# A change to a kernel

A Trainium2 kernel in raw Bass. Each change is traced through the code before it is run; then its result is given, and at the end why.

## The inputs

From the reference program:

~~~python
kernel_name = 'mk_perceiver_d2_seqx_r4_2c201e'
~~~

The reference program's inputs, by name, type and shape:

~~~text
x: float32 [1, 128, 256]
ctx_768: float32 [1, 12544, 192]
L0_xattn_Wq: float32 [256, 512]
L0_xattn_Wk: float32 [192, 512]
L0_xattn_Wv: float32 [192, 512]
L0_xattn_Wo: float32 [512, 256]
L0_xattn_bo: float32 [256]
L0_attn_Wq: float32 [256, 256]
L0_attn_Wk: float32 [256, 256]
L0_attn_Wv: float32 [256, 256]
L0_attn_Wo: float32 [256, 256]
L0_ffn_router_w: float32 [256, 16]
L0_ffn_router_b: float32 [16]
L0_ffn_w_gate: float32 [16, 256, 352]
L0_ffn_w_up: float32 [16, 256, 352]
L0_ffn_w_down: float32 [16, 352, 256]
L0_ffn_sw_gate: float32 [256, 352]
L0_ffn_sw_up: float32 [256, 352]
L0_ffn_sw_down: float32 [352, 256]
L1_xattn_Wq: float32 [256, 256]
L1_xattn_bq: float32 [256]
L1_xattn_Wk: float32 [192, 256]
L1_xattn_bk: float32 [256]
L1_xattn_Wv: float32 [192, 256]
L1_xattn_bv: float32 [256]
L1_xattn_Wo: float32 [256, 256]
L1_xattn_bo: float32 [256]
L1_attn_Wq: float32 [256, 256]
L1_attn_bq: float32 [256]
L1_attn_Wk: float32 [256, 256]
L1_attn_bk: float32 [256]
L1_attn_Wv: float32 [256, 256]
L1_attn_bv: float32 [256]
L1_attn_Wo: float32 [256, 256]
L1_attn_bo: float32 [256]
L1_attn_g1: float32 [256]
L1_attn_be1: float32 [256]
L1_attn_W1: float32 [256, 1024]
L1_attn_b1: float32 [1024]
L1_attn_W2: float32 [1024, 256]
L1_attn_b2: float32 [256]
L1_attn_g2: float32 [256]
L1_attn_be2: float32 [256]
L1_ffn_Wr: float32 [256, 8]
L1_ffn_W1: float32 [8, 256, 1024]
L1_ffn_b1: float32 [8, 1024]
L1_ffn_W2: float32 [8, 1024, 256]
L1_ffn_b2: float32 [8, 256]
~~~

## The kernel

This version passes the check below. Parts that the changes do not touch are left out, as marked.

~~~python
from contextlib import ExitStack
import numpy as np
import concourse.bass as bass
from concourse import mybir
F32 = mybir.dt.float32
F32R = mybir.dt.float32r
U32 = mybir.dt.uint32
BF16 = mybir.dt.bfloat16
ALU = mybir.AluOpType
ACT = mybir.ActivationFunctionType
AX = mybir.AxisListType.X
P = 128
D = 256
DK = 2
C = 192
CB = C - P
S = 12544
TILES = S // P
GT = 2
GROUPS = TILES // GT
GK = GT * P
RAW = 2 * GK
UNITS = 4
HEADS = (8, 16)
HD = (64, 16)
SLOTS = 2
F0 = 352
F0T = 3
E0 = 16
CAP = 20
W0 = 4 * F0T * P + F0T * D
# ... lines 32 to 38 stand in the diff
    inner = HEADS[layer] * HD[layer]
    nb = inner // P
    at, o = {}, 0
    for name, n in ((("wq", DK * inner), ("wk", nb * QS)) if layer == 0 else
                    (("wq", DK * 512), ("wka", D), ("wkb", D), ("bk", D), ("bv", D), ("bq", UNITS))) + (
                    ("wva", inner), ("wvb", inner), ("wo", nb * D), ("bo", D)):
        at[name] = o
        o += n
    return at, o
# ... lines 48 to 61 stand in the diff
        names = {}
        def sem(name):
            if name not in names:
                names[name] = stack.enter_context(nc.semaphore(name))
            return names[name]
        ps = stack.enter_context(nc.psum_tensor("ps", [P, 8, 512], F32))
        raw = [sb(f"raw{s}", [P, RAW]) for s in range(SLOTS)]
        t_ha = [sb(f"t_ha{s}", [P, GK], F32R) for s in range(SLOTS)]
        t_la = [sb(f"t_la{s}", [P, GK], F32R) for s in range(SLOTS)]
        t_b = [sb(f"t_b{s}", [P, GK], F32R) for s in range(SLOTS)]
        t_e = [sb(f"t_e{s}", [CB + 2, GK], F32R) for s in range(SLOTS)]
        q_ha = sb("q_ha", [P, 2048], F32R)
# ... lines 74 to 80 stand in the diff
        wide = sb("wide", [P, W1])
        run = wide[:, 0:2048]
        scr = wide[:, 2048:4096]
        half16 = scr.bitcast(BF16)
        ring = sb("ring", [P, 4 * W0])
        wa = sb("wa", [P, XQ0W])
        wx1 = sb("wx1", [P, XQ1W])
        cst = sb("cst", [P, CONSTW])
        wlb = sb("wlb", [P, LBW])
# ... lines 90 to 92 left out
        wv_lb = sb("wv_lb", [CB, 512], F32R)
# ... lines 94 to 96 left out
        wk_he = sb("wk_he", [CB + 2, D], F32R)
        wk_le = sb("wk_le", [CB + 2, D], F32R)
        v_sb = [sb(f"v_sb{i}", [P, 512]) for i in range(2)]
        ones = sb("ones", [P, CB])
        x = sb("x", [P, D])
        xn = sb("xn", [P, D])
        xt = sb("xt", [P, D])
        ya = sb("ya", [P, D])
        yb = sb("yb", [P, D])
        qt = sb("qt", [P, 512])
        stat = sb("stat", [P, 8, 12])
        sm = sb("sm", [P, 256])
        idx = sb("idx", [P, 8], U32)
        b2 = sb("b2", [E1, D])
# ... lines 111 to 116 stand in the diff
        kv_sb = run
        q_all = probs[:, 2048:4096]
        block = stack.enter_context(nc.Block())
        UNITS1 = (1, 2)
        DEPTH1 = (4, 2)
        BACK1 = (4, 1)
        def tile_buffer(layer, slot, j):
            return 2 * slot + j if layer == 0 else j
        def front_bank(layer, q):
# ... lines 126 to 128 left out
        def unit_halves(tile, odd, rows=slice(0, CB)):
# ... lines 130 to 132 left out
            def link(ins):
                count[0] += 1
                ins.then_inc(sem(name), 1)
                eng.wait_ge(sem(name), count[0])
# ... lines 137 to 150 left out
        def _(sp):
            sp.dma_start(x[:], x_in).then_inc(sem("x_loaded"), 16)
            sp.dma_start(cst[:], const_in).then_inc(sem("const_loaded"), 16)
            wk0 = XQ0["wk"]
            sp.dma_start(wa[:, 0:wk0], xq0_in[:, 0:wk0]).then_inc(sem("wq0_loaded"), 16)
            sp.dma_start(wa[:, wk0:XQ0W], xq0_in[:, wk0:XQ0W]).then_inc(sem("xq0_loaded"), 16)
            def load(layer, g, slot, first):
                if not first:
                    sp.wait_ge(sem(f"hi{layer}"), g - 1)
                sp.dma_start(raw[slot][:], ctx_in[g]).then_inc(sem(f"ctx{slot}"), 16)
            def load_all(g, slot, first):
                if not first:
                    sp.wait_ge(sem("split0"), g - 1)
                sp.dma_start(raw[slot][:], ctx_in[g]).then_inc(sem(f"ctx{slot}"), 16)
            def store_kv(g, slot):
                sp.wait_ge(sem("staged"), 2 * g + 2)
                at = slot * 1024
                sp.dma_start(v_mem[g], stage[:, at:at + 512]).then_inc(sem(f"kv_out{slot}"), 16)
                sp.dma_start(k_mem[g], stage[:, at + 512:at + 1024]).then_inc(sem(f"kv_out{slot}"), 16)
            def load_kv(g, slot, first):
                at = slot * 1024
                if not first:
                    sp.wait_ge(sem("kk"), g - 1)
                sp.dma_start(kv_sb[:, at + 512:at + 1024], k_mem[g]).then_inc(sem(f"k_in{slot}"), 16)
                if not first:
                    sp.wait_ge(sem("v_sb1"), (g - 1) * GT)
                sp.dma_start(kv_sb[:, at:at + 512], v_mem[g]).then_inc(sem(f"v_in{slot}"), 16)
            def max_row(layer):
                sp.wait_ge(sem("max_t"), layer + 1)
                sp.dma_start(scr[CB:CB + 1, 0:HEADS[layer] * P], m_t[0:HEADS[layer], :]).then_inc(sem("max_row"), 16)
# ... lines 181 to 211 left out
            sp.wait_ge(sem("result"), 1)
# ... lines 213 to 215 left out
        def _(pool):
            def load0(e, slot):
                pool.dma_start(ring[:, slot * W0:(slot + 1) * W0], ex0_in[e]).then_inc(sem(f"ring{slot}"), 16)
            one = ones[:, 0:1].to_broadcast([P, GK])
            def round_hi(g, slot, first):
# ... lines 221 to 223 left out
                pool.tensor_tensor(t_e[slot][0:CB, :], raw[slot][0:CB, GK:2 * GK], one[0:CB], ALU.mult)
                pool.tensor_tensor(t_ha[slot][:], raw[slot][:, 0:GK], one, ALU.mult).then_inc(sem("hi0"), 1)
            def split_all(g, slot, first):
# ... lines 227 to 229 left out
                r = raw[slot]
                pool.tensor_tensor(t_e[slot][0:CB, :], r[0:CB, GK:2 * GK], one[0:CB], ALU.mult)
                pool.tensor_tensor(t_ha[slot][:], r[:, 0:GK], one, ALU.mult)
                pool.tensor_tensor(t_b[slot][:], r[:, GK:2 * GK], one, ALU.mult).then_inc(sem("part1"), 1)
# ... lines 234 to 237 left out
                pool.tensor_tensor(t_b[slot][CB:P, :], r[CB:P, GK:2 * GK], t_b[slot][CB:P, :].bitcast(F32),
                                   ALU.subtract).then_inc(sem("hi1"), 1)
                pool.wait_ge(sem("hi1"), g + 1)
            pool.wait_ge(sem("ones"), 1)
            groups(pool, round_hi)
            pool.wait_ge(sem("shift"), 1)
            pool.dma_start(wlb[:, 0:2048], la_in).then_inc(sem("la_loaded"), 16)
            pool.dma_start(wx1[:], xq1_in).then_inc(sem("xq1_loaded"), 16)
            pool.dma_start(b2[:], b2_in).then_inc(sem("b2_loaded"), 16)
            for e in range(4):
# ... lines 248 to 253 stand in the diff
                for k in range(4):
                    pool.wait_ge(sem("down0"), 4 * i + k + 1)
                    load0(4 * i + k + 4, k)
            pool.wait_ge(sem("down0"), 13)
            load0(16, 0)
            pool.wait_ge(sem("split0"), GROUPS)
            pool.wait_ge(sem("pv0"), 2 * TILES)
            groups(pool, split_all)
            pool.wait_ge(sem("lanes"), 2)
            for s in range(SLOTS):
# ... lines 264 to 278 stand in the diff
                act.wait_ge(sem("var"), n + 1)
                act.activation(stat[:, n, 9:10], stat[:, n, 8:9], ACT.Sqrt).then_inc(sem("std"), 1)
            def keep_half(layer, t, q, first):
                units, depth = UNITS1[layer], DEPTH1[layer]
                if not first:
                    act.wait_ge(sem(f"run{layer}"), t - depth + 1)
                for u in range(units):
                    act.wait_ge(sem(f"s1b_{layer}"), t * units + u + 1)
                    c = (q * units + u) * 512
                    act.copy(half16[:, c:c + 512], ps[:, back_bank(layer, q) + u, :]).then_inc(sem(f"half{layer}"), 1)
            def exps(layer, t, j, first):
                units = HEADS[layer] // 4
                if layer == 0:
# ... lines 292 to 294 left out
                    act.copy(v_sb[j][:], ps[:, v_bank[j], :]).then_inc(sem("v_sb0"), 1)
                    if not first:
                        act.wait_ge(sem("lsum"), t - 1)
                for u in range(units):
# ... lines 299 to 302 left out
                    act.activation(probs[:, j * 2048 + u * 512:j * 2048 + (u + 1) * 512], ps[:, s_bank[layer][u], :],
                                   ACT.Exp).then_inc(sem(f"exp{layer}"), 1)
            def keep_keys(g, slot, first):
# ... lines 306 to 308 left out
                act.copy(ke[slot][:, 0:512], ps[:, 6, :]).then_inc(sem("keys1"), 1)
# ... lines 310 to 356 left out
            act.activation(sm[:, 16:32], sm[:, 0:16], ACT.Exp).then_inc(sem("prob_r"), 1)
            def silu(e, par):
# ... lines 359 to 361 left out
                act.activation(probs[:, par * 1024:par * 1024 + 384], ps[:, par, 0:384], ACT.Silu)\
# ... lines 363 to 371 left out
            act.activation(raw[1][:, 0:512], raw[1][:, 0:512], ACT.Exp).then_inc(sem("elu_exp"), 1)
            act.wait_ge(sem("norm_in"), 1)
            act.activation(sm[:, 32:64], sm[:, 0:32], ACT.Sqrt).then_inc(sem("norm_out"), 1)
            root(5)
            act.wait_ge(sem("ff_up"), 1)
            for m in range(F1T):
                last = act.activation(raw[m // 4][:, (m % 4) * P:(m % 4 + 1) * P],
                                      ps[:, m // 4, (m % 4) * P:(m % 4 + 1) * P], ACT.Gelu,
                                      bias=wlb[:, LB["b1"] + m:LB["b1"] + m + 1])
            last.then_inc(sem("ff_hid"), 1)
            root(6)
# ... lines 383 to 398 stand in the diff
                for _ in range(n):
                    pe.matmul(ps[:, bank, 0:P], ident, ident, start=True, stop=True)
            def turn_x(n, k, src, fill=10):
                keep_warm(fill)
                pe.wait_ge(sem("xn"), n + 1)
                pe.transpose(ps[:, 7, 0:128], src[:, 0:128], ident)
                pe.transpose(ps[:, 7, 128:256], src[:, 128:256], ident).then_inc(sem("xt_psum"), 1)
                keep_warm(2)
                pe.wait_ge(sem("xt"), k + 1)
            def mm(o, l, r, k, n, **more):
                return pe.matmul(o, l, r, start=(k == 0), stop=(k == n - 1), **more)
            def fold():
                pe.wait_ge(sem("wq0_loaded"), 16)
                inner = HEADS[0] * HD[0]
                for b in range(4):
                    for k in range(DK):
                        c = XQ0["wq"] + k * inner + b * P
                        last = mm(ps[:, 0, b * P:(b + 1) * P], wa[:, c:c + P], xt[:, k * P:(k + 1) * P], k, DK)
# ... lines 417 to 419 left out
                for c in range(2):
                    for part, (o, m) in enumerate(((0, P), (P, P), (2 * P, CB + 1))):
                        for b in range(2 * c, 2 * c + 2):
                            last = mm(ps[0:m, 1 + 3 * c + part, (b % 2) * 256:(b % 2) * 256 + 256],
                                      wa[:, XQ0["wk"] + b * QS + o:XQ0["wk"] + b * QS + o + m],
# ... lines 425 to 427 left out
            def queries1():
                pe.wait_ge(sem("xq1_loaded"), 16)
                for u in range(UNITS):
                    for k in range(DK):
                        c = XQ1["wq"] + k * 512 + u * P
                        last = mm(ps[:, 0, u * P:(u + 1) * P], wx1[:, c:c + P], xt[:, k * P:(k + 1) * P], k, DK)
                last.then_inc(sem("q_psum"), 1)
            def keys1(g, slot, first):
# ... lines 436 to 439 left out
                for b in range(2):
# ... lines 441 to 446 left out
                    last = mm(o, wk_le[:, ws], t_e[slot][:], 4, 5)
                last.then_inc(sem("k1"), 1)
            def values1(g, slot, first):
                if not first:
                    pe.wait_ge(sem("staged"), 2 * g)
                for j in range(GT):
                    ks = slice(j * P, (j + 1) * P)
# ... lines 454 to 460 left out
            def cross(layer):
# ... lines 462 to 468 left out
                def scores1(g, slot, first, after=False):
# ... lines 470 to 476 left out
                    for j in range(GT):
                        t = g * GT + j
                        q = tile_buffer(layer, slot, j)
                        ks = slice(j * P, (j + 1) * P)
                        fresh = first and t < depth
                        for n in range(2 * units):
                            cs = slice(n * 512, (n + 1) * 512)
                            if n >= units:
                                u = n - units
                                o = ps[:, back_bank(layer, q) + u, :]
                                if not (first and t < BACK1[layer]):
                                    pe.wait_ge(sem(f"half{layer}"), (t - BACK1[layer]) * units + u + 1)
# ... lines 489 to 501 left out
                            elif n == units - 1:
# ... lines 503 to 515 left out
                def turn_lanes(heads, bank):
                    for n, h in enumerate(heads):
                        last = pe.transpose(ps[:, bank + n // 4, (n % 4) * P:(n % 4 + 1) * P],
                                            run[:, h * P:(h + 1) * P], ident)
# ... lines 520 to 524 left out
                keep_warm((4, 8)[layer], 5)
                pe.wait_ge(sem("max_q"), layer + 1)
                pe.transpose(ps[0:heads, 4, 0:P], sm[:, 0:heads], ident).then_inc(sem("max_psum"), 1)
                def values(t, j, slot, skip):
                    if not skip:
                        pe.wait_ge(sem("v_sb0"), t - 1)
                    ks = slice(j * P, (j + 1) * P)
                    o = ps[:, v_bank[j], :]
                    mm(o, t_ha[slot][:, ks], wv_ha[:], 0, 5)
                    mm(o, t_ha[slot][:, ks], wv_la[:], 1, 5)
                    mm(o, t_la[slot][:, ks], wv_ha[:], 2, 5)
                    mm(o, t_b[slot][:, ks], wv_hb[:], 3, 5)
                    mm(o, t_b[slot][0:CB, ks], wv_lb[:], 4, 5).then_inc(sem("v_psum0"), 1)
                def scores2(t, j, slot, u, skip):
                    n = t * units2 + u
                    if not skip:
                        pe.wait_ge(sem(f"exp{layer}"), n + 1 - units2)
                    ks = slice(j * P, (j + 1) * P)
                    cs = slice(u * 512, (u + 1) * 512)
                    o = ps[:, s_bank[layer][u], :]
                    if layer == 0:
                        mm(o, t_ha[slot][:, ks], q_ha[:, cs], 0, 5)
                        mm(o, t_ha[slot][:, ks], q_la[:, cs], 1, 5)
                        mm(o, t_la[slot][:, ks], q_ha[:, cs], 2, 5)
# ... lines 549 to 562 stand in the diff
                    if u == 0:
                        pe.wait_ge(sem(f"v_sb{layer}"), t + 1)
                    for k in range(4):
                        h = 4 * u + k
                        e = probs[:, j * 2048 + h * P:j * 2048 + (h + 1) * P]
                        if layer == 0:
                            last = pe.matmul(ps[64 * (k % 2):64 * (k % 2) + 64, 4, (h // 2) * P:(h // 2 + 1) * P],
                                             v_sb[j][:, h * 64:(h + 1) * 64], e,
                                             start=(start and h < 2), stop=stop, skip_group_check=True)
                        else:
                            last = pe.matmul(ps[32 * k:32 * k + 32, 4, u * P:(u + 1) * P], v_sb[j][:, h * 32:(h + 1) * 32],
                                             e, start=(start and u == 0), stop=stop, skip_group_check=True)
# ... lines 575 to 590 left out
                keep_warm((4, 12)[layer], 5)
# ... lines 592 to 606 left out
            for h in range(8):
                last = pe.matmul(ps[64 * (h % 2):64 * (h % 2) + 64, h // 2, 0:P], ones[:],
                                 run[:, h * P:(h + 1) * P], start=True, stop=True, skip_group_check=True)
# ... lines 610 to 648 left out
            def project(n, src, w, at):
# ... lines 650 to 652 left out
                pe.transpose(ps[:, 7, 128:256], src[:, 128:256], ident).then_inc(sem("head_t_psum"), 1)
# ... lines 654 to 663 left out
            def up0(e, slot, par):
                first = isinstance(e, int)
                pe.wait_ge(sem(f"ring{slot}"), 16 * (e // 4 + 1) if first else 4 * (e - slot) + 16)
# ... lines 667 to 686 left out
            pe.matmul(ps[:, 6, 32:32 + E0], cst[:, CONST["before"]:CONST["before"] + P], sm[:, 64:64 + E0],
                      start=True, stop=True).then_inc(sem("rank"), 1)
# ... lines 689 to 698 left out
            for u in range(4):
                last = pe.transpose(ps[:, 5, u * P:(u + 1) * P], qt[:, u * P:(u + 1) * P], ident)
            last.then_inc(sem("o_t"), 1)
            project(1, yb, wx1, XQ1["wo"])
            turn_x(4, 4, xn)
            pe.wait_ge(sem("lb_loaded"), 16)
            for i, name in enumerate(("wq", "wk", "wv")):
                for k in range(DK):
                    last = mm(ps[:, i // 2, (i % 2) * D:(i % 2) * D + D], xt[:, k * P:(k + 1) * P],
                              wlb[:, LB[name] + k * D:LB[name] + (k + 1) * D], k, DK)
            last.then_inc(sem("qkv_psum"), 1)
            keep_warm(26)
            pe.wait_ge(sem("unit_qk"), 1)
            for b in range(2):
                mm(ps[:, 2, b * P:(b + 1) * P], qt[:, D + b * P:D + (b + 1) * P], ya[:, b * P:(b + 1) * P], 0, 1)
            for b in range(2):
                last = pe.transpose(ps[:, 3, b * P:(b + 1) * P], qt[:, b * P:(b + 1) * P], ident)
            last.then_inc(sem("kv_psum"), 1)
            keep_warm(4, 7)
            pe.wait_ge(sem("kv"), 1)
            for b in range(2):
                last = mm(ps[:, 4, b * P:(b + 1) * P], raw[0][:, b * P:(b + 1) * P], raw[0][:, D + b * P:D + (b + 1) * P], 0, 1)
            last.then_inc(sem("lin_psum"), 1)
            keep_warm(2, 7)
            pe.wait_ge(sem("lin"), 1)
            for b in range(2):
                last = mm(ps[:, 5, 0:D], yb[:, b * P:(b + 1) * P], wlb[:, LB["wo"] + b * D:LB["wo"] + (b + 1) * D], b, 2)
            last.then_inc(sem("y"), 1)
            turn_x(5, 5, ya, fill=14)
            pe.wait_ge(sem("ff_loaded"), 16)
            for m in range(F1T):
                for k in range(DK):
                    last = mm(ps[:, m // 4, (m % 4) * P:(m % 4 + 1) * P], wa[:, k * 1024 + m * P:k * 1024 + (m + 1) * P],
                              xt[:, k * P:(k + 1) * P], k, DK)
            last.then_inc(sem("ff_up"), 1)
            keep_warm(8)
            pe.wait_ge(sem("ff_hid"), 1)
            for m in range(F1T):
                last = mm(ps[:, 5, 0:D], raw[m // 4][:, (m % 4) * P:(m % 4 + 1) * P],
                          wa[:, 2048 + m * D:2048 + (m + 1) * D], m, F1T)
            last.then_inc(sem("y"), 1)
            turn_x(7, 6, xn, fill=24)
# ... lines 741 to 778 stand in the diff
            dve.wait_ge(sem("x_loaded"), 16)
            def norm(n, src, dst, eps, scale=None, shift=None):
                link(dve.bn_stats(stat[:, n, 0:6], src[:]))
                link(dve.bn_aggr(stat[:, n, 6:8], stat[:, n, 0:6]))
                dve.tensor_scalar(stat[:, n, 8:9], stat[:, n, 7:8], eps, None, ALU.add).then_inc(sem("var"), 1)
                dve.wait_ge(sem("std"), n + 1)
                link(dve.reciprocal(stat[:, n, 10:11], stat[:, n, 9:10]))
                last = dve.tensor_scalar(dst[:], src[:], stat[:, n, 6:7], stat[:, n, 10:11], ALU.subtract, ALU.mult)
                if scale is not None:
                    link(last)
                    link(dve.tensor_tensor(dst[:], dst[:], scale, ALU.mult))
                    last = dve.tensor_tensor(dst[:], dst[:], shift, ALU.add)
                last.then_inc(sem("xn"), 1)
                dve.wait_ge(sem("xn"), n + 1)
            def take_xt(k):
                dve.wait_ge(sem("xt_psum"), k + 1)
                dve.tensor_copy(xt[:], ps[:, 7, 0:D]).then_inc(sem("xt"), 1)
            def spread(ap, n):
                return ap.unsqueeze(2).to_broadcast([P, ap.shape[1], n])
            def fold():
                for s in range(SLOTS):
                    link(dve.memset(t_e[s][CB:CB + 2, :].bitcast(F32), 1.0))
# ... lines 801 to 804 left out
                link(dve.tensor_scalar(qt[:], ps[:, 0, :], float(HD[0]) ** -0.5, None, ALU.mult))
                for b in range(4):
                    last = dve.tensor_tensor(
                        scr[:, b * 2 * P:(b + 1) * 2 * P].rearrange("p (h q) -> p h q", h=2),
                        qt[:, b * P:(b + 1) * P].unsqueeze(1).to_broadcast([P, 2, P]),
                        spread(cst[:, CONST["mask2"]:CONST["mask2"] + 2], P), ALU.mult)
                last.then_inc(sem("q_diag"), 1)
                for c in range(2):
                    dve.wait_ge(sem("q_folded"), c + 1)
                    b = 1 + 3 * c
                    cs = slice(c * 512, (c + 1) * 512)
                    dve.tensor_copy(q_ha[:, cs], ps[:, b, :])
                    dve.tensor_copy(q_b[:, cs], ps[:, b + 1, :])
                    link(dve.tensor_copy(q_he[0:CB + 1, cs], ps[0:CB + 1, b + 2, :]))
                    dve.tensor_tensor(q_la[:, cs], ps[:, b, :], q_ha[:, cs].bitcast(F32), ALU.subtract)
                    dve.tensor_tensor(q_le[0:CB, cs], ps[0:CB, b + 2, :], q_he[0:CB, cs].bitcast(F32), ALU.subtract)\
                       .then_inc(sem("q_chunk"), 1)
            def queries1():
                dve.wait_ge(sem("q_psum"), 2)
                for u in range(UNITS):
                    link(dve.tensor_scalar(qt[:, u * P:(u + 1) * P], ps[:, 0, u * P:(u + 1) * P],
                                           wx1[:, XQ1["bq"] + u:XQ1["bq"] + u + 1], float(HD[1]) ** -0.5, ALU.add, ALU.mult))
# ... lines 827 to 844 left out
            def clear_maxima(layer):
                half = HEADS[layer] * 64
# ... lines 847 to 865 left out
                link(dve.tensor_scalar(yb[two, 0:D], yb[two, 0:D], cst[two, CONST["pick"] + 1:CONST["pick"] + 2], None, ALU.mult))
# ... lines 867 to 869 left out
            def cross(layer):
                heads = HEADS[layer]
                units2 = heads // 4
                half = heads * 64
# ... lines 874 to 880 left out
                def maxima(g, slot, first):
                    for j in range(GT):
# ... lines 883 to 891 left out
                        dve.wait_ge(sem(f"half{layer}"), (t + 1) * UNITS1[layer])
# ... lines 893 to 898 left out
                dve.tensor_copy(run[:, half:2 * half], run16).then_inc(sem("lanes"), 1)
# ... lines 900 to 939 left out
                def keep_keys(g, slot, first):
# ... lines 941 to 943 left out
                    at = (slice(0, CB), slice(CB, P))
# ... lines 945 to 947 left out
                    dve.tensor_copy(unit_halves(kk[slot], 1, at[1]), keys[1]).then_inc(sem("kk_hi"), 1)
# ... lines 949 to 955 left out
                def sum_lanes(t, j, first):
# ... lines 957 to 960 left out
                    else:
                        dve.wait_ge(sem("lsum"), t)
                        dve.tensor_tensor(run[:, 0:1024], run[:, 0:1024], e, ALU.add).then_inc(sem("lsum"), 1)
# ... lines 964 to 976 left out
                if layer == 0:
                    dve.tensor_tensor(q_le[CB:CB + 1, 0:1024], q_he[CB:CB + 1, :].bitcast(F32),
                                      scr[CB:CB + 1, 0:1024], ALU.subtract).then_inc(sem("shift"), 1)
                else:
                    dve.tensor_scalar(q_le[CB:CB + 1, :], scr[CB:CB + 1, :], -1.0, None, ALU.mult).then_inc(sem("shift"), 1)
# ... lines 982 to 988 left out
            def add_y(n, bank, bias):
                dve.wait_ge(sem("y"), n + 1)
                link(dve.tensor_tensor(ya[:], ps[:, bank, 0:D], bias, ALU.add))
                dve.tensor_tensor(x[:], x[:], ya[:], ALU.add).then_inc(sem("x_done"), 1)
            def heads_out(n, bank):
                dve.tensor_copy(qt[:], ps[:, bank, :]).then_inc(sem("o_sb"), 1)
# ... lines 995 to 999 left out
            def head_t(n):
                dve.wait_ge(sem("head_t_psum"), n + 1)
                dve.tensor_copy(xt[:], ps[:, 7, 0:D]).then_inc(sem("head_t"), 1)
            cross(0)
            for b in range(4):
# ... lines 1005 to 1007 left out
                dve.tensor_tensor(qt[:, bs], ps[:, 4, bs], probs[:, bs], ALU.mult).then_inc(sem("ot"), 1)
# ... lines 1009 to 1031 left out
            for c in range(4):
# ... lines 1033 to 1036 left out
                dve.tensor_tensor(r4, r4, spread(sm[:, 4 * c:4 * c + 4], P), ALU.subtract).then_inc(sem("logit_a"), 1)
# ... lines 1038 to 1041 left out
            dve.tensor_tensor(x[:], ps[:, 5, 0:D], x[:], ALU.add).then_inc(sem("x_done"), 1)
            dve.wait_ge(sem("x_done"), 2)
            def softmax_small(n, width, bias):
# ... lines 1045 to 1051 left out
                dve.tensor_scalar(lg, lg, sm[:, 48:49], None, ALU.subtract).then_inc(sem("logit_r"), 1)
# ... lines 1053 to 1067 left out
            dve.tensor_tensor(sm[:, 64:80], sm[:, 128:144], sm[:, 144:160], ALU.add).then_inc(sem("chosen"), 1)
# ... lines 1069 to 1074 left out
            dve.wait_ge(sem("rank"), 1)
            link(dve.scalar_tensor_tensor(sm[:, 176:192], ps[:, 6, 32:32 + E0], float(CAP), sm[:, 160:176],
                                          ALU.is_lt, ALU.mult))
            def hidden0(e, par):
# ... lines 1079 to 1081 left out
                dve.tensor_tensor(probs[:, 2048 + par * 1024:2048 + par * 1024 + 384], ps[:, 2 + par, 0:384],
                                  probs[:, par * 1024:par * 1024 + 384], ALU.mult).then_inc(sem("hid0"), 1)
            def sum0(e, par):
                dve.wait_ge(sem("down0"), e + 1)
                if isinstance(e, int) and e == 0:
                    dve.tensor_tensor(ya[:], ps[:, 4, 0:D], xn[:], ALU.add).then_inc(sem("acc0"), 1)
# ... lines 1088 to 1103 left out
            dve.tensor_tensor(x[:], x[:], ya[:], ALU.add).then_inc(sem("x_done"), 1)
# ... lines 1105 to 1107 left out
            dve.tensor_tensor(yb[:], yb[:], wx1[:, XQ1["bv"]:XQ1["bv"] + D], ALU.add).then_inc(sem("head_out"), 1)
            head_t(1)
            add_y(2, 5, wx1[:, XQ1["bo"]:XQ1["bo"] + D])
            dve.wait_ge(sem("x_done"), 4)
            def lb(name, n=D):
                return wlb[:, LB[name]:LB[name] + n]
            norm(4, x, xn, 1e-5)
            take_xt(4)
            dve.wait_ge(sem("qkv_psum"), 2)
            link(dve.tensor_tensor(qt[:], ps[:, 0, :], lb("bqk", 512), ALU.add))
            link(dve.tensor_tensor(ya[:], ps[:, 1, 0:D], lb("bv"), ALU.add))
            dve.tensor_scalar(raw[1][:, 0:512], qt[:], 0.0, None, ALU.min).then_inc(sem("elu_in"), 1)
            dve.wait_ge(sem("elu_exp"), 1)
            link(dve.tensor_scalar(raw[0][:, 0:512], raw[1][:, 0:512], -1.0, None, ALU.add))
            link(dve.scalar_tensor_tensor(qt[:], qt[:], 0.0, raw[0][:, 0:512], ALU.max, ALU.add))
            link(dve.tensor_tensor(raw[0][:, 0:512], qt[:], qt[:], ALU.mult))
            dve.tensor_reduce(sm[:, 0:32], raw[0][:, 0:512].rearrange("p (h d) -> p h d", h=32), AX, ALU.add)\
               .then_inc(sem("norm_in"), 1)
            dve.wait_ge(sem("norm_out"), 1)
            link(dve.reciprocal(sm[:, 64:96], sm[:, 32:64]))
            qt3 = qt[:].rearrange("p (h d) -> p h d", h=32)
            dve.tensor_tensor(qt3, qt3, spread(sm[:, 64:96], 16), ALU.mult).then_inc(sem("unit_qk"), 1)
            dve.wait_ge(sem("kv_psum"), 1)
            diag = spread(cst[:, CONST["mask8"]:CONST["mask8"] + 8], 16)
            for b in range(2):
                link(dve.scalar_tensor_tensor(raw[0][:, b * P:(b + 1) * P].rearrange("p (h d) -> p h d", h=8),
                                              ps[:, 2, b * P:(b + 1) * P].rearrange("p (h d) -> p h d", h=8), 0.25, diag,
                                              ALU.mult, ALU.mult))
            dve.tensor_copy(raw[0][:, D:2 * D], ps[:, 3, 0:D]).then_inc(sem("kv"), 1)
            dve.wait_ge(sem("lin_psum"), 1)
            dve.tensor_copy(yb[:], ps[:, 4, 0:D]).then_inc(sem("lin"), 1)
            dve.wait_ge(sem("y"), 4)
            link(dve.tensor_tensor(ya[:], ps[:, 5, 0:D], lb("bo"), ALU.add))
            link(dve.tensor_tensor(yb[:], ya[:], xn[:], ALU.add))
            norm(5, yb, ya, 1e-12, lb("g1"), lb("be1"))
            take_xt(5)
            dve.wait_ge(sem("y"), 5)
            link(dve.tensor_tensor(yb[:], ps[:, 5, 0:D], lb("b2"), ALU.add))
            link(dve.tensor_tensor(yb[:], yb[:], ya[:], ALU.add))
            norm(6, yb, ya, 1e-12, lb("g2"), lb("be2"))
            dve.tensor_tensor(x[:], x[:], ya[:], ALU.add).then_inc(sem("x_done"), 1)
            dve.wait_ge(sem("x_done"), 5)
            norm(7, x, xn, 1e-5)
            take_xt(6)
            softmax_small(1, E1, None).then_inc(sem("scores_r"), 1)
            dve.wait_ge(sem("scores_t"), 1)
            link(dve.tensor_copy(sel[:, 0:P], ps[0:E1, 6, 128:256]))
            link(dve.tensor_copy(sel[:, P:2 * P], ps[0:E1, 6, 128:256]))
            for r in range(TOPK // 8):
# ... lines 1157 to 1175 stand in the diff
def rows(v):
    return np.broadcast_to(np.asarray(v).reshape(1, -1), (P, np.asarray(v).size))
def twice(w):
    u = w.reshape(w.shape[0], UNITS, 1, CB)
    return np.broadcast_to(u, (w.shape[0], UNITS, 2, CB)).reshape(w.shape[0], -1)
def xq0_pack(wq, wk, wv, wo, bo):
    nb = wq.shape[1] // P
    kt = wk.T.reshape(nb, P, C)
    kt = np.concatenate([kt[:, :, 0:P], kt[:, :, P:], kt[:, :, P:], kt[:, :, P:], np.zeros((nb, P, 1), wk.dtype)], 2)
    return np.concatenate([tiles(wq), kt.transpose(1, 0, 2).reshape(P, -1), wv[0:P], np.concatenate([wv[P:], wv[P:]], 0),
                           tiles(wo), rows(bo)], 1)
def xq1_pack(wq, wk, wv, wo, bo, bq, bk, bv):
    return np.concatenate([tiles(twice(wq)), wk[0:P], np.concatenate([wk[P:], wk[P:]], 0), rows(bk),
                           rows(bv), twice(bq.reshape(1, -1)).reshape(UNITS, P).T, wv[0:P],
                           np.concatenate([wv[P:], wv[P:]], 0), tiles(wo), rows(bo)], 1)
def constants():
    p = np.arange(P)
    f = np.float32
    return (np.eye(P, dtype=f), (p[:, None] < p[None, :]).astype(f),
            np.where(p[None, :] > p[:, None], f(-1e30), f(0)).astype(f),
            (p[:, None] // 64 == np.arange(2)[None, :]).astype(f),
# ... lines 1197 to 1203 stand in the diff
    a = {k: np.asarray(v) for k, v in inputs.items()}
    ctx = a["ctx_768"].reshape(GROUPS, P, GT, C)
    turned = ctx.transpose(0, 3, 2, 1)
    pack = np.concatenate([turned[:, 0:P].reshape(GROUPS, P, GK),
                           np.concatenate([turned[:, P:], turned[:, P:]], 1).reshape(GROUPS, P, GK)], 2)
    first, last = constants()
    def wide_f(w):
        return np.concatenate([w, np.zeros((*w.shape[:-1], F0T * P - F0), w.dtype)], -1)
    def expert0(g, u, d):
        dp = np.concatenate([d, np.zeros((F0T * P - F0, D), d.dtype)], 0)
# ... lines 1214 to 1220 stand in the diff
        "x_in": a["x"][0],
        "ctx_in": pack,
        "xq0_in": xq0_pack(a["L0_xattn_Wq"], a["L0_xattn_Wk"], a["L0_xattn_Wv"], a["L0_xattn_Wo"], a["L0_xattn_bo"]),
        "xq1_in": xq1_pack(*(a["L1_xattn_" + n] for n in ("Wq", "Wk", "Wv", "Wo", "bo", "bq", "bk", "bv"))),
        "const_in": np.concatenate([*first, rows(a["L0_ffn_router_b"]), tiles(a["L0_ffn_router_w"]), *last], 1),
        "la_in": np.concatenate([tiles(a["L0_attn_" + n].T) for n in ("Wq", "Wk", "Wv", "Wo")], 1),
        "lb_in": np.concatenate([tiles(L1["Wq"]), tiles(L1["Wk"]), tiles(L1["Wv"]), tiles(L1["Wo"]), tiles(a["L1_ffn_Wr"]),
                                 rows(L1["bq"]), rows(L1["bk"]), rows(L1["bv"]), rows(L1["bo"]), rows(L1["g1"]),
                                 rows(L1["be1"]), rows(L1["b2"]), rows(L1["g2"]), rows(L1["be2"]),
                                 L1["b1"].reshape(F1T, P).T], 1),
# ... lines 1231 to 1236 stand in the diff
    given, aps = {}, []
    for name, v in arrays.items():
        v = np.ascontiguousarray(v)
        given[name] = v
        aps.append(nc.dram_tensor(name, v.shape, mybir.dt.from_np(v.dtype), kind="ExternalInput").ap())
    out = nc.dram_tensor("out", (P, D), F32, kind="ExternalOutput").ap()
    k_mem = nc.dram_tensor("k_mem", (GROUPS, P, 2 * GK), F32).ap()
    v_mem = nc.dram_tensor("v_mem", (GROUPS, P, 2 * GK), F32).ap()
    perceiver(nc, *aps, k_mem, v_mem, out)
    r = run_bass_kernel_spmd(nc, [given], core_ids=[0])
    return r.results[0]["out"].reshape(1, P, D)
~~~

## The check

Each version is built for the chip and then run in the instruction-level simulator with its race detector on. The run must end, and the outputs must be finite and agree with the reference within bounds. A version can fail by a data race, a semaphore race, a deadlock, NaN or inf, wrong values, a read of memory that it has not written, or a refusal by the build. The simulator fills memory that was never written with NaN and refuses most reads of bytes that still belong to an earlier tile.

## Change 1, to the kernel above

~~~diff
--- before.py
+++ after.py
@@ -32,7 +32,7 @@
 F1T = 8
 E1 = 8
 TOPK = 32
-W1 = DK * F1T * P + F1T * D + F1T
+W1 = DK * F1T * P + F1T * D
 QS = P + P + CB + 1
 LOWEST = -3.0e38
 def xq_offsets(layer):
@@ -48,14 +48,14 @@
 XQ0, XQ0W = xq_offsets(0)
 XQ1, XQ1W = xq_offsets(1)
 CONST = {"ident": 0, "before": 128, "causal": 256, "mask2": 384, "mask8": 386, "iota": 394, "rb": 410, "rw": 426,
-         "mask4": 458, "pick": 462}
-CONSTW = 464
+         "mask4": 458, "pick": 462, "slot": 464}
+CONSTW = 464 + TOPK
 LA = {"wq": 0, "wk": 512, "wv": 1024, "wo": 1536}
 LB = {"wq": 0, "wk": 512, "wv": 1024, "wo": 1536, "wr": 2048, "bqk": 2064, "bv": 2576, "bo": 2832,
       "g1": 3088, "be1": 3344, "b2": 3600, "g2": 3856, "be2": 4112, "b1": 4368}
 LBW = 4376
 FFW = DK * 1024 + F1T * D
-def perceiver(nc, x_in, ctx_in, xq0_in, xq1_in, const_in, la_in, lb_in, ff_in, ex0_in, ex1_in, b2_in, k_mem, v_mem, out):
+def perceiver(nc, x_in, ctx_in, xq0_in, xq1_in, const_in, la_in, lb_in, ff_in, ex0_in, ex1_in, b1_in, own_in, b2_in, k_mem, v_mem, out):
     with ExitStack() as stack:
         def sb(name, shape, dt=F32):
             return stack.enter_context(nc.sbuf_tensor(name, shape, dt))
@@ -74,7 +74,7 @@
         q_la = sb("q_la", [P, 1024], F32R)
         q_b = sb("q_b", [P, 1024], F32R)
         q_he = sb("q_he", [P, 1024], F32R)
-        q_le = sb("q_le", [CB + 1, 2048], F32R)
+        q_le = sb("q_le", [P, 2048], F32R)
         kk = (q_la, q_b)
         ke = (q_he, sb("ke", [P, 1024], F32R))
         probs = sb("probs", [P, W1])
@@ -111,6 +111,15 @@
         m_t = sb("m_t", [16, P])
         sel = sb("sel", [E1, 4 * P])
         ident = cst[:, 0:128]
+        def pieces(*parts):
+            return [t[:, o * 1024:(o + 1) * 1024] for t, n in parts for o in range(n)]
+        expert1 = [pieces((ring, 4)), pieces((ring[:, W1:2 * W1], 4)), pieces((probs, 4)), pieces((wide, 4)),
+                   pieces((ring, 4)), pieces((ring[:, W1:2 * W1], 4)),
+                   pieces((wx1, 2), (wlb, 2)), pieces((wa, 4))]
+        rest = ring[:, 2 * W1:4 * W0]
+        one_hot, gates = rest[:, 0:E1 * TOPK], rest[:, E1 * TOPK:2 * E1 * TOPK]
+        b1 = rest[0:2 * E1, 2 * E1 * TOPK:2 * E1 * TOPK + 512]
+        own = wa[0:2 * E1, FFW:FFW + 512]
         s_bank = ((0, 1), (0, 1, 3, 7))
         v_bank = (2, 3)
         stage = probs[:, 0:2048]
@@ -248,6 +257,7 @@
                 load0(e, e)
             pool.wait_ge(sem("x_done"), 1)
             pool.dma_start(wa[:, 0:FFW], ff_in).then_inc(sem("ff_loaded"), 16)
+            pool.dma_start(own, own_in).then_inc(sem("own_loaded"), 16)
             pool.wait_ge(sem("x_done"), 2)
             pool.dma_start(wlb[:], lb_in).then_inc(sem("lb_loaded"), 16)
             with pool.Fori(0, 3) as i:
@@ -264,15 +274,27 @@
                 pool.memset(ke[s][CB:CB + 1, :].bitcast(F32), 1.0).then_inc(sem("ke_ones"), 1)
             pool.wait_ge(sem("down0"), E0 + 1)
             pool.wait_ge(sem("shift"), 2)
-            pool.dma_start(ring[:, 0:W1], ex1_in[0]).then_inc(sem("big0"), 16)
-            pool.dma_start(ring[:, W1:2 * W1], ex1_in[1]).then_inc(sem("big1"), 16)
+            pool.dma_start(b1, b1_in).then_inc(sem("b1_loaded"), 16)
+            def load1(e, some=range(4)):
+                for i in some:
+                    pool.dma_start(expert1[e][i], ex1_in[e, :, i * 1024:(i + 1) * 1024])\
+                        .then_inc(sem(f"w{1 + i // 2}_{e}"), 16)
+            load1(0)
+            load1(1)
             pool.wait_ge(sem("x_done"), 4)
-            pool.dma_start(probs[:], ex1_in[2]).then_inc(sem("big2"), 16)
-            pool.dma_start(wide[:], ex1_in[3]).then_inc(sem("big3"), 16)
-            big = (ring[:, 0:W1], ring[:, W1:2 * W1], probs[:], wide[:])
-            for e in range(4, E1):
-                pool.wait_ge(sem("down1"), e - 3)
-                pool.dma_start(big[e % 4], ex1_in[e]).then_inc(sem(f"big{e % 4}"), 16)
+            load1(2)
+            load1(3)
+            load1(6, range(2))
+            pool.wait_ge(sem("y"), 4)
+            load1(6, range(2, 4))
+            pool.wait_ge(sem("y"), 5)
+            load1(7)
+            pool.wait_ge(sem("up1"), 2)
+            load1(4, range(2))
+            load1(5, range(2))
+            pool.wait_ge(sem("down1"), 1)
+            load1(4, range(2, 4))
+            load1(5, range(2, 4))
         @block.scalar
         def _(act):
             def root(n):
@@ -383,16 +405,11 @@
             root(7)
             act.wait_ge(sem("logit_r"), 2)
             act.activation(sm[:, 16:24], sm[:, 0:8], ACT.Exp).then_inc(sem("prob_r"), 1)
-            big = (ring[:, 0:W1], ring[:, W1:2 * W1], probs[:], wide[:])
-            for e in range(E1):
-                act.wait_ge(sem("up1"), e + 1)
-                if e >= 2:
-                    act.wait_ge(sem("down1"), e - 1)
-                for m in range(F1T):
-                    last = act.activation(wa[:, (e % 2) * 1024 + m * P:(e % 2) * 1024 + (m + 1) * P],
-                                          ps[:, 2 * (e % 2) + m // 4, (m % 4) * P:(m % 4 + 1) * P], ACT.Gelu,
-                                          bias=big[e % 4][:, W1 - F1T + m:W1 - F1T + m + 1])
-                last.then_inc(sem("gelu1"), 1)
+            for i in range(4):
+                act.wait_ge(sem("up1"), i + 1)
+                if i >= 2:
+                    act.wait_ge(sem("h_t"), i - 1)
+                act.activation(raw[i % 2][:], ps[:, i, :], ACT.Gelu).then_inc(sem("gelu1"), 1)
         @block.tensor
         def _(pe):
             def keep_warm(n, bank=3):
@@ -549,14 +566,14 @@
                         mm(o, t_b[slot][:, ks], q_b[:, cs], 3, 5)
                         if skip and u == 0:
                             pe.wait_ge(sem("shift"), 1)
-                        last = mm(o, t_e[slot][0:CB + 1, ks], q_le[:, cs], 4, 5)
+                        last = mm(o, t_e[slot][0:CB + 1, ks], q_le[0:CB + 1, cs], 4, 5)
                     else:
                         us = slice(u * GK + j * P, u * GK + (j + 1) * P)
                         mm(o, kk[slot][:, us], q_ha[:, cs], 0, 2)
                         if skip and u == 0:
                             pe.wait_ge(sem("ke_ones"), 2)
                             pe.wait_ge(sem("shift"), 2)
-                        last = mm(o, ke[slot][0:CB + 1, us], q_le[:, cs], 1, 2)
+                        last = mm(o, ke[slot][0:CB + 1, us], q_le[0:CB + 1, cs], 1, 2)
                     last.then_inc(sem(f"s2_{layer}"), 1)
                 def products(t, j, slot, u, start, stop):
                     pe.wait_ge(sem(f"exp{layer}"), t * units2 + u + 1)
@@ -741,38 +758,79 @@
             for k in range(DK):
                 last = mm(ps[:, 6, 0:E1], xt[:, k * P:(k + 1) * P], wlb[:, LB["wr"] + k * E1:LB["wr"] + (k + 1) * E1], k, DK)
             last.then_inc(sem("router"), 1)
-            big = (ring[:, 0:W1], ring[:, W1:2 * W1], probs[:], wide[:])
-            def up1(e):
-                pe.wait_ge(sem(f"big{e % 4}"), 16 * (e // 4 + 1))
-                if e >= 2:
-                    pe.wait_ge(sem("gelu1"), e - 1)
-                for m in range(F1T):
-                    for k in range(DK):
-                        c = k * F1T * P + m * P
-                        last = mm(ps[:, 2 * (e % 2) + m // 4, (m % 4) * P:(m % 4 + 1) * P], big[e % 4][:, c:c + P],
-                                  xt[:, k * P:(k + 1) * P], k, DK)
-                last.then_inc(sem("up1"), 1)
-            def down1(e):
-                pe.wait_ge(sem("gelu1"), e + 1)
-                if e >= 2:
-                    pe.wait_ge(sem("acc1"), e - 1)
-                for m in range(F1T):
-                    c = DK * F1T * P + m * D
-                    last = mm(ps[:, 4 + e % 2, 0:D], wa[:, (e % 2) * 1024 + m * P:(e % 2) * 1024 + (m + 1) * P],
-                              big[e % 4][:, c:c + D], m, F1T)
-                last.then_inc(sem("down1"), 1)
-            up1(0)
+            pe.wait_ge(sem("b1_loaded"), 16)
+            pe.wait_ge(sem("own_loaded"), 16)
+            for i in range(4):
+                at = (i % 2) * 2 * P + (i // 2) * P
+                pe.matmul(ps[:, i, :], own[:, at:at + P], b1, start=True, stop=False, skip_group_check=True)
             pe.wait_ge(sem("scores_r"), 1)
             pe.transpose(ps[0:E1, 6, 128:256], sm[:, 32:32 + E1], ident).then_inc(sem("scores_t"), 1)
-            up1(1)
+            keep_warm(10, 5)
             pe.wait_ge(sem("picked"), 1)
             pe.transpose(ps[:, 6, 256:256 + E1], sel[:, 3 * P:4 * P], ident[0:E1, 0:E1])
+            pe.transpose(ps[:, 6, 256 + E1:256 + 2 * E1], sel[:, 2 * P:3 * P], ident[0:E1, 0:E1]).then_inc(sem("weights_psum"), 1)
             pe.wait_ge(sem("b2_loaded"), 16)
-            mm(ps[:, 7, 0:D], sel[:, 3 * P:4 * P], b2[:], 0, 1).then_inc(sem("weights_psum"), 1)
-            for e in range(E1):
-                down1(e)
-                if e + 2 < E1:
-                    up1(e + 2)
+            pe.matmul(ps[:, 7, 0:D], sel[:, 3 * P:4 * P], b2[:], start=True, stop=False, skip_group_check=True)
+            pe.wait_ge(sem("taken"), 1)
+            pe.matmul(ps[:, 6, 272:272 + E1], cst[:, CONST["before"]:CONST["before"] + P], sm[:, 88:96], start=True,
+                      stop=True).then_inc(sem("rank"), 1)
+            keep_warm(3, 5)
+            pe.wait_ge(sem("one_hot"), 1)
+            for k in range(DK):
+                last = mm(ps[:, 4, k * D:(k + 1) * D], xn[:, k * P:(k + 1) * P], one_hot, 0, 1)
+            last.then_inc(sem("gathered"), 1)
+            pe.wait_ge(sem("gates"), 1)
+            for b in range(2):
+                last = pe.transpose(ps[:, 5, b * P:(b + 1) * P], gates[:, b * P:(b + 1) * P], ident)
+            last.then_inc(sem("gates_t"), 1)
+            def up1(b):
+                for half in range(2):
+                    for k in range(DK):
+                        for c in range(4):
+                            e = 4 * b + c
+                            if half == 0 and k == 0:
+                                pe.wait_ge(sem(f"w1_{e}"), 32)
+                            last = pe.matmul(ps[32 * c:32 * c + 32, 2 * b + half, :], qt[:, k * D + e * TOPK:k * D + (e + 1) * TOPK],
+                                             expert1[e][k][:, half * 512:(half + 1) * 512], start=False, stop=(k == DK - 1),
+                                             skip_group_check=True)
+                    last.then_inc(sem("up1"), 1)
+            def turn1(b):
+                for half in range(2):
+                    pe.wait_ge(sem("gelu1"), 2 * b + half + 1)
+                    if b:
+                        pe.wait_ge(sem("ht"), half + 1)
+                    elif half:
+                        pe.wait_ge(sem("gates_sb"), 1)
+                    for m in range(4):
+                        last = pe.transpose(ps[:, 4 + half, m * P:(m + 1) * P], raw[half][:, m * P:(m + 1) * P], ident)
+                    last.then_inc(sem("h_t"), 1)
+            def down1(b):
+                bank = (6, 0)[b]
+                for m in range(F1T):
+                    if m % 4 == 0:
+                        pe.wait_ge(sem("ht"), 2 * b + m // 4 + 1)
+                    for c in range(4):
+                        if m == 0:
+                            pe.wait_ge(sem(f"w2_{4 * b + c}"), 32)
+                        last = pe.matmul(ps[32 * c:32 * c + 32, bank, 0:D],
+                                         v_sb[m // 4][:, (m % 4) * P + 32 * c:(m % 4) * P + 32 * c + 32],
+                                         expert1[4 * b + c][2 + m // 4][:, (m % 4) * D:(m % 4 + 1) * D],
+                                         start=(m == 0), stop=(m == F1T - 1), skip_group_check=True)
+                last.then_inc(sem("down1"), 1)
+            def spread1(b):
+                pe.wait_ge(sem("out_sb"), b + 1)
+                last = pe.matmul(ps[:, 7, 0:D], yb[:, b * P:(b + 1) * P], (ya, xt)[b][:], start=False, stop=(b == 1),
+                                 skip_group_check=True)
+                return last
+            pe.wait_ge(sem("tokens"), 1)
+            up1(0)
+            turn1(0)
+            down1(0)
+            up1(1)
+            turn1(1)
+            spread1(0)
+            down1(1)
+            spread1(1).then_inc(sem("moe_out"), 1)
         @block.vector
         def _(dve):
             link = chain(dve, "dve_step")
@@ -1157,19 +1215,36 @@
                 cur, nxt = 1 + r % 2, 1 + (r + 1) % 2
                 link(dve.max(sm[0:E1, 64:72], sel[:, cur * P:(cur + 1) * P]))
                 link(dve.match_replace(sel[:, nxt * P:(nxt + 1) * P], sm[0:E1, 64:72], sel[:, cur * P:(cur + 1) * P], -1.0))
-            dve.scalar_tensor_tensor(sel[:, 3 * P:4 * P], sel[:, nxt * P:(nxt + 1) * P], 0.0, sel[:, 0:P],
-                                     ALU.is_lt, ALU.mult).then_inc(sem("picked"), 1)
+            link(dve.scalar_tensor_tensor(sel[:, 3 * P:4 * P], sel[:, nxt * P:(nxt + 1) * P], 0.0, sel[:, 0:P],
+                                          ALU.is_lt, ALU.mult))
+            assert nxt == 1
+            dve.tensor_scalar(sel[:, 2 * P:3 * P], sel[:, P:2 * P], 0.0, None, ALU.is_lt).then_inc(sem("picked"), 1)
             dve.wait_ge(sem("weights_psum"), 1)
-            link(dve.tensor_copy(sm[:, 80:88], ps[:, 6, 256:264]))
-            link(dve.tensor_tensor(x[:], ps[:, 7, 0:D], x[:], ALU.add))
-            for e in range(E1):
-                dve.wait_ge(sem("down1"), e + 1)
-                if e:
-                    dve.wait_ge(sem("acc1"), e)
-                dve.scalar_tensor_tensor(x[:], ps[:, 4 + e % 2, 0:D], sm[:, 80 + e:81 + e], x[:], ALU.mult, ALU.add)\
-                   .then_inc(sem("acc1"), 1)
-            dve.wait_ge(sem("acc1"), E1)
-            dve.tensor_copy(ya[:], x[:]).then_inc(sem("result"), 1)
+            dve.tensor_copy(sm[:, 80:96], ps[:, 6, 256:272]).then_inc(sem("taken"), 1)
+            dve.wait_ge(sem("taken"), 1)
+            dve.wait_ge(sem("rank"), 2)
+            link(dve.tensor_copy(sm[:, 96:104], ps[:, 6, 272:280]))
+            hot3 = one_hot.rearrange("p (e s) -> p e s", e=E1)
+            slots = cst[:, CONST["slot"]:CONST["slot"] + TOPK].unsqueeze(1).to_broadcast([P, E1, TOPK])
+            link(dve.tensor_tensor(hot3, slots, spread(sm[:, 96:104], TOPK), ALU.is_equal))
+            dve.tensor_tensor(hot3, hot3, spread(sm[:, 88:96], TOPK), ALU.mult).then_inc(sem("one_hot"), 1)
+            dve.wait_ge(sem("one_hot"), 1)
+            dve.tensor_tensor(gates.rearrange("p (e s) -> p e s", e=E1), hot3, spread(sm[:, 80:88], TOPK), ALU.mult)\
+               .then_inc(sem("gates"), 1)
+            dve.wait_ge(sem("gathered"), 1)
+            dve.tensor_copy(qt[:], ps[:, 4, :]).then_inc(sem("tokens"), 1)
+            dve.wait_ge(sem("gates_t"), 1)
+            dve.tensor_copy(yb[:], ps[:, 5, 0:D]).then_inc(sem("gates_sb"), 1)
+            for b in range(2):
+                for half in range(2):
+                    dve.wait_ge(sem("h_t"), 2 * b + half + 1)
+                    if b:
+                        dve.wait_ge(sem("down1"), 1)
+                    dve.tensor_copy(v_sb[half][:], ps[:, 4 + half, :]).then_inc(sem("ht"), 1)
+                dve.wait_ge(sem("down1"), b + 1)
+                dve.tensor_copy((ya, xt)[b][:], ps[:, (6, 0)[b], 0:D]).then_inc(sem("out_sb"), 1)
+            dve.wait_ge(sem("moe_out"), 1)
+            dve.tensor_tensor(x[:], ps[:, 7, 0:D], x[:], ALU.add).then_inc(sem("result"), 1)
 def tiles(w, n=P):
     k = w.shape[0] // n
     return w.reshape(k, n, w.shape[1]).transpose(1, 0, 2).reshape(n, -1)
@@ -1197,7 +1272,12 @@
             (p[:, None] // 16 == np.arange(8)[None, :]).astype(f),
             np.broadcast_to(np.arange(E0, dtype=f)[None, :], (P, E0))), (
             (p[:, None] % 64 // 16 == np.arange(4)[None, :]).astype(f),
-            (p[:, None] == CB + np.arange(2)[None, :]).astype(f))
+            (p[:, None] == CB + np.arange(2)[None, :]).astype(f),
+            np.broadcast_to(np.arange(TOPK, dtype=f)[None, :], (P, TOPK)))
+def owners():
+    col = np.arange(4 * P)
+    owner = col // (2 * P) * E1 + col // P % 2 * 4 + col % P // TOPK
+    return (np.arange(2 * E1)[:, None] == owner[None, :]).astype(np.float32)
 def kernel(**inputs):
     import concourse.bacc as bacc
     from concourse.bass_utils import run_bass_kernel_spmd
@@ -1214,7 +1294,7 @@
         return np.concatenate([tiles(wide_f(g)), tiles(wide_f(u)), tiles(dp)], 1)
     ex0 = np.stack([expert0(a["L0_ffn_sw_gate"], a["L0_ffn_sw_up"], a["L0_ffn_sw_down"])]
                    + [expert0(a["L0_ffn_w_gate"][e], a["L0_ffn_w_up"][e], a["L0_ffn_w_down"][e]) for e in range(E0)])
-    ex1 = np.stack([np.concatenate([tiles(a["L1_ffn_W1"][e]), tiles(a["L1_ffn_W2"][e]), a["L1_ffn_b1"][e].reshape(F1T, P).T], 1)
+    ex1 = np.stack([np.concatenate([tiles(a["L1_ffn_W1"][e]), tiles(a["L1_ffn_W2"][e])], 1)
                     for e in range(E1)])
     L1 = {k[8:]: v for k, v in a.items() if k.startswith("L1_attn_")}
     arrays = {
@@ -1231,6 +1311,8 @@
         "ff_in": np.concatenate([tiles(L1["W1"]), tiles(L1["W2"])], 1),
         "ex0_in": ex0,
         "ex1_in": ex1,
+        "b1_in": a["L1_ffn_b1"].reshape(E1, 2, 512).transpose(1, 0, 2).reshape(2 * E1, 512),
+        "own_in": owners(),
         "b2_in": a["L1_ffn_b2"],
     }
     nc = bacc.Bacc("TRN2", target_bir_lowering=False, num_devices=1)
~~~

### Trace

1. Hunks in order.
- W1 drops to 4096, narrowing `probs`, `wide` and the `ex1_in` rows.
- `cst` gains 32 `slot` columns.
- New inputs are `b1_in` and `own_in`.
- `q_le` grows to 128 partitions.
- `pieces`, `expert1`, `one_hot`, `gates`, `b1` and `own` are views of `ring`, `wa`, `wx1`, `wlb`, `probs` and `wide`.
- Pool loads experts in 1024-column pieces under `w1_e` and `w2_e`.
- ACT runs four Gelus from banks 0-3 into `raw`.
- PE puts biases in banks 0-3, gathers in 4, transposes in 4 and 5, down-projects in 6 and 0, and sums in 7.
- DVE builds the one-hot, copies results, and writes `x` with `result`.
- The host packs follow.

2. Do the views fit? W0 = 1536+768 = 2304, so `ring` is 9216 wide. Two experts take 8192 and `rest` is 1024: one_hot 0:256, gates 256:512, b1 512:1024. XQ0W = 1024+1284+512+512+1024+256 = 4612, so `own` at 4096:4608 fits. XQ1W = 3332 and LBW = 4376 both exceed 2048. Constants: 458+4+2+32 = 496 = CONSTW. SBUF growth is 128-64 = 64 bytes per partition, and the 65-row `q_le` already reserved its bytes on all partitions. Nothing overlaps.

3. Can the early DMAs overwrite live data? `own` is loaded after `x_done` 1, when layer 0's `bo` has been read through a linked add. `b1` and experts 0 and 1 are loaded after `down0` reaches 17, the last reader of `ring`. Experts 2 and 3 follow `x_done` 4, as `probs` and `wide` did before. Expert 6's first half takes `wx1` 0:2048 after `x_done` 4. The last shown reader of `wx1` is `add_y(2, ...)`, which is linked. Its second half takes `wlb` 0:2048 after `y` 4, the increment that follows the `wo` matmuls. `wr` at 2048 and the later biases are outside. Expert 7 takes `wa` 0:4096 after `y` 5, following the feed-forward matmuls, and `own` begins at 4096.

4. Reloading `ring`: pieces 0 and 1 of experts 4 and 5 wait for `up1` 2, when both halves of batch 0 have used W1. Pieces 2 and 3 wait for `down1` 1. Each semaphore receives exactly two DMAs, and PE waits for the full 32, so no partial completions can meet the wait. PE reaches `up1(1)` only after `down1(0)`, so neither Pool wait depends on a later PE step.

5. Bias layout. For i = 3, half is 1 and b is 1, and `at` = 256+128 = 384. Column 384+32c has owner 8+4+c. `b1_in` row half*8+e is 8+4+c for e = 4+c. For i = 2, `at` = 128 and owner 4+c matches half 0. These matmuls have K = 16 from partition 0 and cover all 128 output partitions with start=True. Later quadrant matmuls use start=False, so they add. Could a warm-up destroy a bias? `keep_warm` defaults to bank 3, but the later calls are `keep_warm(10, 5)` and `keep_warm(3, 5)`. The default calls in `turn_x` precede the bias.

6. Selection. Rounds 0..3 end with nxt = 2, 1, 2, 1, so the assert holds. The result is linked before `sel` 2P:3P is overwritten. PE transposes weights to bank 6 columns 256:264 and the mask to 264:272. DVE copies sixteen columns to `sm` 80:96 and raises `taken`. PE waits for it before writing `rank` at 272:280. DVE waits for `rank` 2, since layer 0 raised it once. Strict `before` gives each chosen token its count of earlier ones, 0..31, matching `slot`. DVE waits or links at each of its own read-after-writes.

7. Gather: `xn` as stationary and `one_hot` as moving give features by 256 slots for each k in bank 4. The second start=True clears bits but not data. `qt` at k*256+e*32 is then the expert's 32-column stationary, and `expert1[e][k]` is the k-th W1 block. Output partitions 32c and banks 2b+half agree with the bias. `raw` is exactly 512 wide.

8. Turn and down. `gates_t` guards the bank 5 copy to `yb`, and `gates_sb` guards the transpose back into bank 5. Bank 4 was released by `tokens`. Gelu 2 waits `h_t` 1 and Gelu 3 waits `h_t` 2, protecting `raw`. For batch 1, PE waits `ht` 1 then 2 before reusing banks 4 and 5. DVE waits `down1` 1 before overwriting `v_sb`. W2 block m is piece 2+m//4 at (m%4)*256. `down1(0)` uses bank 6 after `one_hot`, which follows DVE's last copy of that bank. `down1(1)` uses bank 0, whose Gelu finished. start at m = 0 clears only its own quadrant.

9. Is there a circular wait around batch 1? PE order is up1(1), turn1(1), spread1(0), down1(1). DVE raises `ht` 2, then waits `down1` 1 and raises `out_sb` 1, all available before PE needs them. DVE then waits `h_t` 3 and 4, raised by turn1(1), and supplies `ht` 3 and 4 for down1(1). Finally `out_sb` 2 releases spread1(1). It closes.

10. Final sum. Transposed gates block b has rows 32c+s for expert 4b+c, the same rows as `ya` or `xt`. Bank 7 opens with the b2 product, start=True, and both spreads add; no other write to bank 7 falls between. DVE adds the residual.

11. Which bytes go out? The removed line was `dve.tensor_copy(ya[:], x[:])` with `result`; the new one writes `x` with `result`, and `ya` now holds batch 0's expert outputs. The DMA after `sp.wait_ge(sem("result"), 1)` is left out. If it reads `ya`, the output is wrong; if `x`, it is right. The printed lines do not decide this, and it stays open.

12. Remaining legality: the PSUM operands of DVE are one per instruction and fp32, both-SBUF inputs start at partition 0, and Pool touches no PSUM. PE and the readers use different banks at each overlap. Left-out uses of `q_le` cannot be checked; the shown matmuls are cut to `0:CB + 1`.

13. Every printed path closes. The riskiest new access is the reload of `ring` beneath batch 0, closed by `pool.wait_ge(sem("up1"), 2)` and `pool.wait_ge(sem("down1"), 1)`. The remaining danger is wrong values through the unseen output source. The forecast is a pass, held with reserve.

Verdict before the run: it passes the check (chance of passing: 70 in 100).

### Result

The version passed the check.

## Why change 1 passed

A near version failed with a data race:

~~~text
PsumBankConflict: PSUM bank conflict (core 0): PE WRITE(ps) and the earlier DVE READ(ps) both use PSUM bank 5, partitions 0-31, and nothing orders them: the earlier instruction is DVE instruction #1385 and engine PE is only synchronized with DVE instructions through #1384.
Prior Instruction I-3971 : DVE TensorCopy wait:S[gates_t]>=1 out=[dt.float32@yb_set:[[256, 128], [1, 256]]] in=[dt.float32@ps_set+2560:[[4096, 128], [1, 256]]]  update:S[dve_step]++1
[cut]
~~~

From that version to this one:

~~~diff
--- before.py
+++ after.py
@@ -800,4 +800,6 @@
                     if b:
                         pe.wait_ge(sem("ht"), half + 1)
+                    elif half:
+                        pe.wait_ge(sem("gates_sb"), 1)
                     for m in range(4):
                         last = pe.transpose(ps[:, 4 + half, m * P:(m + 1) * P], raw[half][:, m * P:(m + 1) * P], ident)
@@ -1233,5 +1235,5 @@
             dve.tensor_copy(qt[:], ps[:, 4, :]).then_inc(sem("tokens"), 1)
             dve.wait_ge(sem("gates_t"), 1)
-            link(dve.tensor_copy(yb[:], ps[:, 5, 0:D]))
+            dve.tensor_copy(yb[:], ps[:, 5, 0:D]).then_inc(sem("gates_sb"), 1)
             for b in range(2):
                 for half in range(2):
~~~

The easiest place to break is PSUM bank 5 in batch 0. PE transposes the gates into it and raises `gates_t`. DVE then runs `dve.tensor_copy(yb[:], ps[:, 5, 0:D])`, and PE returns to the same bank in `turn1(0)`, half 1, with `pe.transpose(ps[:, 4 + half, ...])`.

The near version's message names that copy as DVE instruction #1385. It was wrapped in `link`, so it raised only `dve_step`, on which DVE itself waits. PE was synchronized through #1384, likely the `tokens` copy into `qt`. The PE write's instruction is not printed, but it is likely the first half-1 transpose. The wait on `gelu1` orders ACT, not this DVE read.

This version raises `gates_sb` on the copy, and PE runs `pe.wait_ge(sem("gates_sb"), 1)` before that transpose. Half 0 uses bank 4, released by `tokens`. For batch 1, `ht` values 1 and 2 release banks 4 and 5.

The deciding rule is in the message and on the PSUM page: two engines on one bank and quadrant must be ordered, whatever the addresses. The page adds that the chip does not arbitrate but raises an error. The near version on a chip is not run.

The trace in hindsight. Step 8 decided it, with "`gates_sb` guards the transpose back into bank 5", the pair that raced in the near version. Step 13 names the `ring` reload as riskiest. Its two waits do close it, but the demonstrated danger was bank 5. Steps 11 and 12 rest on left-out lines. The pass settles step 11: after `result` the unseen store must deliver the final `x`, since `ya` holds batch 0's expert outputs. It also shows that the left-out uses of `q_le` built and ran under the check.

To carry over. When a kernel reuses a PSUM bank for a second PE result, check that what PE waits on before writing again covers the other engine's read of the first result, as a semaphore raised by that read or by a later compute instruction of that engine does; a same-engine chain such as `dve_step` does not order PE.
